# A change to a kernel

A Trainium2 kernel in raw Bass. Each change is traced through the code before it is run; then its result is given, and at the end why.

## The inputs

The reference program's inputs, by name, type and shape:

~~~text
L0_attn_x: float32 [2, 1024, 512]
L0_attn_wq: float32 [512, 512]
L0_attn_wk: float32 [512, 512]
L0_attn_wv: float32 [512, 512]
L0_attn_wo: float32 [512, 512]
L0_ffn_W_base: float32 [512, 512]
L0_ffn_b_base: float32 [512]
L0_ffn_W_router: float32 [8, 512]
L0_ffn_A_stack: float32 [8, 16, 512]
L0_ffn_B_stack: float32 [8, 512, 16]
~~~

## The kernel

This version passes the check below. Parts that the changes do not touch are left out, as marked.

~~~python
from contextlib import ExitStack
import numpy as np
import concourse.bass as bass
from concourse import mybir
F32 = mybir.dt.float32
F32R = mybir.dt.float32r
BF16 = mybir.dt.bfloat16
U32 = mybir.dt.uint32
ACT = mybir.ActivationFunctionType
ALU = mybir.AluOpType
AX = mybir.AxisListType
P = 128
B, S, D = 2, 1024, 512
H, HD = 32, 16
E, R = 8, 16
ER = E * R
KT = D // P
CHUNK = 512
CHUNKS = S // CHUNK
TPC = CHUNK // P
NCH = B * CHUNKS
QH = 4
NG = H // QH
ROUNDS = B * NG
GW = QH * HD
TT = S // P
PARTS = 3
SLOTS = 6
KROWS = SLOTS * HD
MROWS = KROWS + 2
THETA = 10000.0
EPS = 1e-5
SCALE = float(HD) ** -0.5
LORA_SCALE = 32.0 / R
MASKED = -1e30
RING = 3
FLIGHT = 2
PC = 4
TILES = B * TT
K_WEIGHTS, V_WEIGHTS = 1, 3
STATS_AT = 0
WEIGHT_TURNS = KT + 3
STAGED = 16 * (4 + KT)
def max_tasks():
    tasks = []
    for i in [*range(TPC, TT), *range(TPC)]:
        width = (i + 1) * P
        for part, w in enumerate([min(width, CHUNK)] + ([width - CHUNK] if width > CHUNK else [])):
            per = min(QH, CHUNK // w)
            per = 1 if per == 3 else per
            for h in range(0, QH, per):
                tasks.append((i, part, h, per, w))
    return tasks
def preln_block(nc, x, wq, wk, wv, wo, w_base, b_base, w_router, a_stack, b_stack, cos_t, sin_t, consts, out):
    tasks = max_tasks()
    NT = len(tasks)
    units = [(1, j) for j in range(TT)] + [(0, j) for j in range(TPC)]
    NU = len(units)
    assert NU % RING == 0 and NT % 2 == 0 and ROUNDS % RING == 1
    last_of = {1: TT - 1, 0: TPC - 1}
    width = [CHUNK - max(0, j - c * TPC) * P for c, j in units]
    pieces_of_work = [(u, k) for u in range(1, NU) for k in range(3)]
    spans = [width[u] if k < 2 else width[u - 1] for u, k in pieces_of_work]
    LATE = sum(t[0] >= TPC for t in tasks)
    FIRST = 2
    extras, given = {"begin": [*range(FIRST)]}, FIRST
    for k, piece in enumerate(pieces_of_work):
        upto = max(given, NT * sum(spans[:k + 1]) // sum(spans))
        here = []
        for f in range(given, upto):
            here.append(f)
            if f == LATE + 2:
                here.append("M1")
        if piece == (3, 2):
            here.append("R")
        given = upto
        extras[piece] = here
    extras["end"] = ["M0"]
    order = [e for here in extras.values() for e in here]
    turn_of = {e: k for k, e in enumerate(e for e in order if e != "R")}
    TURNS = len(turn_of)
    FIRST_TURNS = NT + 2
    BANKS = 3
    between = [("V", t) for t in range(TPC)] + [("W", g) for g in range(KT)]
    late_turns = [("W", g) for g in range(KT, WEIGHT_TURNS)]
    for f in range(NT):
        between.append(f)
        if f % 4 == 3 and late_turns:
            between.append(late_turns.pop(0))
        if f == LATE + 2:
            between.append("M1")
    between.append("M0")
    assert not late_turns
    ring_order = [e for e in between if not isinstance(e, tuple)]
    assert given == NT and RING % BANKS == 0
    with ExitStack() as ctx:
        def sb(name, shape, dt=F32):
            return ctx.enter_context(nc.sbuf_tensor(name, shape, dt))
        def sem(name):
            return ctx.enter_context(nc.semaphore(name))
        v_all = sb("v_all", [P, TT, ROUNDS * GW])
# ... lines 102 to 104 left out
        mask_k = sb("mask_k", [P, P], BF16)
        wo_hl = sb("wo_hl", [P, 2, KT, D], F32R)
        wb_hl = sb("wb_hl", [P, 2, KT, D], F32R)
        ar_hl = sb("ar_hl", [P, 2, KT, ER + E], F32R)
# ... lines 109 to 117 left out
        KB = 256
        def slicer(tensor):
            return lambda at, n: tensor[:, int(at * KB):int((at + n) * KB)]
        with ExitStack() as stage:
            def own(name, shape, dt=F32):
                return stage.enter_context(nc.sbuf_tensor(name, shape, dt))
            w_hl = own("w_hl", [P, 2, 3, KT, D], F32R)
            xT_hl = own("xT_hl", [P, 2, 2, KT, CHUNK], F32R)
            region = slicer(own("arena1", [P, 44 * KB]))
        xin = region(0, 8).rearrange("p (t d) -> p t d", t=TPC)
# ... lines 128 to 132 left out
        with ExitStack() as stage:
            region = slicer(stage.enter_context(nc.sbuf_tensor("arena2", [P, 124 * KB], F32)))
# ... lines 135 to 140 left out
        att = region(92, 32).rearrange("p (k n) -> p k n", k=KT * B)
        wo_st = region(8, 8).rearrange("p (k n) -> p k n", k=KT)
        a_st = region(32, 2)
        b_st = region(34, 2).rearrange("p (o e r) -> p o e r", o=KT, e=E)
        r_st = region(36, 2)[0:E]
        with ExitStack() as stage:
            stage.enter_context(nc.sbuf_tensor("last_slot", [P, 8 * KB], F32))
            at_hl = stage.enter_context(nc.sbuf_tensor("at_hl", [P, FLIGHT, 2, KT, P], F32R))
            xnT_hl = stage.enter_context(nc.sbuf_tensor("xnT_hl", [P, FLIGHT, 2, KT, P], F32R))
            hT_hl = stage.enter_context(nc.sbuf_tensor("hT_hl", [P, FLIGHT, 2, P], F32R))
            region = slicer(stage.enter_context(nc.sbuf_tensor("arena3", [P, 17 * KB], F32)))
# ... lines 152 to 154 left out
        ps = ctx.enter_context(nc.psum_tensor("ps", [P, 8, 512], F32))
        outs = nc.dram_tensor("outs", [ROUNDS, QH, 2 * HD, S], F32).ap()
        recs = nc.dram_tensor("recs", [ROUNDS, QH, S], F32).ap()
        pieces = nc.dram_tensor("pieces", [2, PARTS, ROUNDS, QH, HD, S], BF16).ap()
# ... lines 159 to 174 left out
        comb1 = small[:, 240:272].rearrange("p (u n) -> p u n", u=4)
        consts_loaded, staged_wb, staged = sem("consts_loaded"), sem("staged_wb"), sem("staged")
        weights_loaded = [sem(f"weights_loaded{w}") for w in range(3)]
        wh_ready, wl_ready, wl_ready_pool = sem("wh_ready"), sem("wl_ready"), sem("wl_ready_pool")
        xh_ready, wth_ready, tr_high = sem("xh_ready"), sem("wth_ready"), sem("tr_high")
        tables_loaded = [sem(f"tables_loaded{c}") for c in range(CHUNKS)]
        x_loaded = sem("x_loaded")
# ... lines 182 to 186 left out
        dve_step = sem("dve_step")
        tp_ready, xT_ready = sem("tp_ready"), sem("xT_ready")
        qk_ready, qf_ready = sem("qk_ready"), sem("qf_ready")
        v_ready, v_copied = sem("v_ready"), sem("v_copied")
        t1_ready, ro_ready, p1_ready, r1_ready, p2_ready, p3_ready = (
# ... lines 192 to 212 left out
        TP, QK = (0, 1), (2, 3, 4, 5)
        def v_bank(k, t):
            return 2 if k == NCH - 1 and t == TPC - 1 else (7, 6)[t % 2]
        KS_BANK, RING_BANK, O_BANK = 0, 4, 7
        BASE, WO_BANK, XT_BANK, HT_BANK, AR_BANK = 0, 2, 4, 5, 6
        MAXIMA_DONE = BANKS + FIRST_TURNS + (ROUNDS - 1) * TURNS
        PV_DONE = RING + ROUNDS * NU
        PERIOD = 2 * RING
        LOOPED = (ROUNDS - 1 - RING) // PERIOD * PERIOD
        assert LOOPED == 2 * PERIOD
        def tile_of(n):
            return n % NG // 2 * B + n // NG
        def looped_tile(i, u):
            return i * (tile_of(PERIOD + u) - tile_of(u)) + tile_of(u)
        def turn(n, e):
            if isinstance(n, int) and n == -1:
                return ring_order.index(e)
            return n * TURNS + (FIRST_TURNS + turn_of[e])
        def ring_bank(n, s, e):
            if isinstance(n, int):
                return RING_BANK + turn(n, e) % BANKS
            return RING_BANK + (FIRST_TURNS + s * TURNS + turn_of[e]) % BANKS
        def all_steps(eng, step, after={}):
            for t in range(FLIGHT):
                step(t, t)
                if t in after:
                    after[t]()
            with eng.Fori(0, (TILES - 2 * FLIGHT) // FLIGHT) as i:
                for u in range(FLIGHT):
                    step(i * FLIGHT + FLIGHT + u, u)
            for t in range(TILES - FLIGHT, TILES + 2):
                step(t, t % FLIGHT)
        def has(t, ahead):
            return not isinstance(t, int) or 0 <= t + ahead < TILES
        def att_tile(t):
            return att.rearrange("p (k b) n -> p k (b n)", b=B)[:, :, bass.ds(t * P, P)]
        def weight_turn(g):
            bank = ps[:, TP[g % 2]]
            if g < KT:
                return wb_hl[:, :, g], bank
            if g == KT:
                return ar_hl[:, :, :, 0:ER], bank.rearrange("p (k n) -> p k n", k=KT)
            if g == KT + 1:
                return ar_hl[:, :, :, ER:ER + E], bank[:, 0:KT * E].rearrange("p (k n) -> p k n", k=KT)
            return bt_hl[:], bank
        def alone(eng):
            eng.sem_inc(carried, 1)
# ... lines 260 to 262 left out
        def _(sp):
# ... lines 264 to 276 left out
            def load_round(n, s):
                for qk, dst, use in ((0, qs, (0, 0, 0, 1, 1, 2)), (1, ks, (0, 1, 2, 0, 1, 0))):
                    for slot, part in enumerate(use):
                        src = pieces[qk, part].rearrange("n h d t -> d n h t")[:, bass.ds(n, 1)].rearrange("d n h t -> d (n h) t")
                        if qk == 0:
                            src = src.rearrange("d h (c t) -> d c h t", c=CHUNKS)
                        sp.dma_start(dst[HD * slot:HD * (slot + 1), s], src).then_inc(stack_loaded[s], 16)
            def next_x(k):
                if k <= NCH:
                    sp.wait_ge(tp_ready, TPC * k)
                if k < NCH:
                    sp.dma_start(xin, xrows[k]).then_inc(x_loaded, 16)
                elif k == NCH:
                    sp.dma_start(wb_st, w_base.rearrange("(o p) n -> p o n", p=P)).then_inc(staged_wb, 16)
            next_x(1)
            for k in range(NCH):
                b, c = k // CHUNKS, k % CHUNKS
                for m in range(2 * KT):
                    t = 2 * KT * k + m
                    if k == NCH - 1 and m == 2 * KT - 2:
                        sp.wait_ge(qk_ready, NCH * 2 * KT)
                        load_round(0, 0)
                    sp.wait_ge(p3_ready, 2 + t + 1)
# ... lines 300 to 302 left out
                next_x(k + 2)
            sp.dma_start(a_st, a_stack.rearrange("e r n -> (e r) n")).then_inc(staged, 16)
            sp.dma_start(r_st, w_router).then_inc(staged, 16)
            for o in range(KT):
                sp.dma_start(b_st[:, o], b_stack[:, o * P:(o + 1) * P, :].rearrange("e p r -> p e r")).then_inc(staged, 16)
            sp.dma_start(wo_st, wo.rearrange("(k p) n -> p k n", p=P)).then_inc(staged, 16)
            sp.dma_start(bias[:], b_base.partition_broadcast(P)).then_inc(staged, 16)
            def load_rows(n, s, c):
                sp.wait_ge(bank_emptied, BANKS + turn(n - 1, ("M0", "M1")[c]) + 1)
                for a in range(2):
                    sp.dma_start(qs[KROWS + a:KROWS + a + 1, s, c].rearrange("p h (i t) -> p (h i) t", t=P),
                                 mrow[0:QH * TPC, c, a, :]).then_inc(rows_loaded[c], 16)
            def store_outputs(n, cc):
                sp.wait_ge(o_copied, 2 * n + cc + 2)
                alone(sp)
                c = CHUNKS - 1 - cc
                dst = outs[bass.ds(n, 1), :, :, c * CHUNK:(c + 1) * CHUNK].rearrange("n h r q -> (n h r) q")
                sp.dma_start(dst, ot[:, cc]).then_inc(ot_stored[cc], 16)
            def load_outputs(n, tile, half):
                sp.wait_ge(divided, n + 1)
                alone(sp)
                for cc in range(CHUNKS):
                    sp.wait_ge(ot_stored[cc], 16 * (n + 2))
                alone(sp)
                src = outs[bass.ds(n, 1)]
                dst = att[half * GW:(half + 1) * GW, bass.ds(tile, 1)].rearrange("p o n -> p (o n)")
                sp.dma_start(dst, src[:, :, 0:HD].rearrange("n h d q -> (n h) d q")).then_inc(att_loaded[half], 16)
                sp.wait_ge(rec_ready, n + 1)
                alone(sp)
                sp.dma_start(rc[:], src[:, :, HD].rearrange("n h (x w) -> (n h) x w", x=P // QH)).then_inc(dens_loaded, 16)
            def spread_reciprocals(n, half):
                sp.wait_ge(rec_ready, n + 2)
                alone(sp)
                flat = recs[bass.ds(n, 1)].rearrange("n h q -> (n h) q")
                sp.dma_start(flat.rearrange("h (x w) -> h x w", x=P // QH), rc[:]).then_inc(rec_stored, 16)
                sp.wait_ge(rec_stored, 16 * (n + 1))
                alone(sp)
                src = flat.unsqueeze(1).broadcast_to([QH, HD, S])
                sp.dma_start(rcb[half * GW:(half + 1) * GW], src).then_inc(rcb_loaded[half], 16)
            def sp_round(n, u, tile, load=True):
                load_rows(n + 1, (u + 1) % RING, 1)
                store_outputs(n, 0)
                load_rows(n + 1, (u + 1) % RING, 0)
                store_outputs(n, 1)
                load_outputs(n, tile, u % 2)
                if load:
                    sp.wait_ge(pv_done, RING + NU * (n + 1))
                    load_round(n + RING, u % RING)
                spread_reciprocals(n, u % 2)
            for s in range(PC):
                sp.wait_ge(stored[s], 16 * (1 + NCH * 2 * KT // PC))
            sp.wait_ge(v_copied, 2 + TPC * NCH)
            sp.wait_ge(wt_copied, WEIGHT_TURNS)
            sp.wait_ge(wo_low, 1)
            load_round(1, 1)
# ... lines 358 to 384 left out
        def _(pool):
            nc.gpsimd.memset(mhalf, -0.5).then_inc(half_ready, 1)
            pool.sem_inc(p3_ready, 2)
            nc.gpsimd.memset(rc[:], 1.0).then_inc(dens_loaded, 16)
            pool.sem_inc(divided, 2)
            pool.wait_ge(half_ready, 1)
            def low_weights(w):
                pool.wait_ge(wh_ready, w + 1)
                nc.gpsimd.tensor_tensor(w_hl[:, 1, w], w_raw[:, w], w_hl[:, 0, w].bitcast(F32), ALU.subtract).then_inc(
                    wl_ready_pool, 1)
            def rstd_of(k):
                pool.wait_ge(aggr_done, k + 1)
                nc.gpsimd.tensor_scalar(veps, mv[:, :, 1], EPS, 1.0, ALU.add, ALU.mult).then_inc(eps_added, 1)
                pool.wait_ge(eps_added, k + 1)
                nc.gpsimd.tensor_tensor(rstd, veps, mhalf, ALU.pow).then_inc(rstd_ready, 1)
            rstd_of(0)
            for k in range(NCH):
                c = k % CHUNKS
                if k + 1 < NCH:
                    rstd_of(k + 1)
                pool.wait_ge(tables_loaded[c], 32)
                for m in range(2 * KT + 2):
                    t = k * 2 * KT + m
                    if m < 2 * KT:
                        pool.wait_ge(qf_ready, t + 1)
                        pool.wait_ge(r1_ready, t + 1)
                        nc.gpsimd.tensor_tensor(ro[:, m % 2], qf[:, m % 2], cs[:, 0, c * CHUNK:(c + 1) * CHUNK],
                                                ALU.mult).then_inc(t1_ready, 1)
                    if m >= 2:
                        pool.wait_ge(p2_ready, t - 1)
                        v = (m - 2) % PC
                        nc.gpsimd.tensor_tensor(pc[:, v, 2], r1[:, m % 2], pc[:, v, 1], ALU.subtract).then_inc(p3_ready, 1)
                    if k == 0 and m in (K_WEIGHTS, V_WEIGHTS):
                        low_weights(1 if m == K_WEIGHTS else 2)
            pool.wait_ge(qk_ready, NCH * 2 * KT)
            pool.wait_ge(p3_ready, 2 + NCH * 2 * KT)
            nc.gpsimd.memset(ks[KROWS:MROWS, 0], 1.0).then_inc(ones_set, 1)
            pool.wait_ge(ones_set, 1)
            pool.wait_ge(wth_ready, 2)
            nc.gpsimd.tensor_tensor(wo_hl[:, 1], wo_st, wo_hl[:, 0].bitcast(F32), ALU.subtract).then_inc(wo_low, 1)
            pool.wait_ge(wt_copied, KT)
            pool.wait_ge(v_copied, 2 + TPC * NCH)
            nc.gpsimd.memset(vs[:, :, :, :, HD:2 * HD], 1.0).then_inc(ones_set, 1)
            def gather_v(n, s):
                src = v_all[:, :, bass.ds(n * GW, GW)].rearrange("p j (h d) -> p j h d", h=QH)
                nc.gpsimd.tensor_copy(vs[:, s, :, :, 0:HD], src).then_inc(vs_ready, 1)
            def divide(n, tile, half):
                pool.wait_ge(att_loaded[half], (n - half) * 8 + 16)
                pool.wait_ge(rcb_loaded[half], (n - half) * 8 + 16)
                pool.wait_ge(divided, n + 2)
                rows = slice(half * GW, (half + 1) * GW)
                a = att[rows, bass.ds(tile, 1)].rearrange("p o n -> p (o n)")
                nc.gpsimd.tensor_tensor(a, a, rcb[rows], ALU.mult).then_inc(divided, 1)
            def pool_round(n, u, tile, gather=True):
                if gather:
                    pool.wait_ge(pv_done, RING + NU * (n + 1))
                    pool.wait_ge(divided, n + 2)
                    gather_v(n + RING, u % RING)
                pool.wait_ge(vs_ready, n + RING + 1 if gather else ROUNDS)
                divide(n, tile, u % 2)
            for n in range(RING):
                gather_v(n, n)
            pool.wait_ge(vs_ready, RING)
            pool.wait_ge(wt_copied, WEIGHT_TURNS)
            nc.gpsimd.memset(ks[KROWS:MROWS, 1:RING], 1.0).then_inc(ones_set, 1)
            pool.wait_ge(ones_set, 3)
# ... lines 451 to 455 left out
            def divide_last():
                pool.wait_ge(x1b_ready, FLIGHT + FLIGHT)
                divide(ROUNDS - 1, tile_of(ROUNDS - 1), (ROUNDS - 1) % 2)
                pool.wait_ge(divided, 2 + ROUNDS)
                pool.sem_inc(tiles_there, TT)
            def low_att(t, u):
                pool.wait_ge(ath_ready, t + 1)
                nc.gpsimd.tensor_tensor(at_hl[:, u, 1], att_tile(t), at_hl[:, u, 0].bitcast(F32), ALU.subtract).then_inc(
                    atl_ready, 1)
            def pool_step(t, u):
                if has(t, 1):
                    low_att(t + 1, (u + 1) % FLIGHT)
                if has(t, 0):
                    pool.wait_ge(aggr3, t + 1)
                    alone(pool)
                    nc.gpsimd.tensor_scalar(veps[:, u:u + 1], mv[:, u, 1:2], EPS, 1.0, ALU.add, ALU.mult).then_inc(eps3, 1)
                    pool.wait_ge(eps3, t + 1)
                    nc.gpsimd.tensor_tensor(rstd[:, u:u + 1], veps[:, u:u + 1], mhalf[:, 0:1], ALU.pow).then_inc(rstd3, 1)
                    pool.wait_ge(y_read, t + 1)
                    nc.gpsimd.tensor_tensor(x1b[:, u], x1[:, u], bias[:], ALU.add).then_inc(x1b_ready, 1)
# ... lines 476 to 481 left out
        def _(act):
            act.sem_inc(v_copied, 2)
            def high_weights(w):
                act.wait_ge(weights_loaded[w], 16)
                nc.scalar.copy(w_hl[:, 0, w], w_raw[:, w]).then_inc(wh_ready, 1)
            def high_x(k, t):
                act.wait_ge(tp_ready, k * TPC + t + 1)
                nc.scalar.copy(xT_hl[:, k % 2, 0, :, t * P:(t + 1) * P],
                               ps[:, TP[t % 2]].rearrange("p (k n) -> p k n", k=KT)).then_inc(xh_ready, 1)
            def copy_v(k, t):
                act.wait_ge(v_ready, k * TPC + t + 1)
                nc.scalar.copy(v_all[:, k % CHUNKS * TPC + t, k // CHUNKS * D:(k // CHUNKS + 1) * D], ps[:, v_bank(k, t)]).then_inc(
                    v_copied, 1)
            high_weights(0)
            for t in range(TPC):
                high_x(0, t)
            for k in range(NCH):
                for m in range(2 * KT + 2):
                    t = k * 2 * KT + m
                    if m < 2 * KT:
                        act.wait_ge(qk_ready, t + 1)
                        nc.scalar.copy(qf[:, m % 2], ps[:, QK[m % 4]]).then_inc(qf_ready, 1)
                    if 1 <= m <= 2 * KT:
                        v = (m - 1) % PC
                        act.wait_ge(ro_ready, t)
                        act.wait_ge(stored[v], 16 + 16 * (k * (2 * KT // PC) + (m - 1) // PC))
                        nc.scalar.copy(pc[:, v, 0], ro[:, (m - 1) % 2]).then_inc(p1_ready, 1)
                    if m >= 2:
                        act.wait_ge(r1_ready, t + 1)
                        nc.scalar.copy(pc[:, (m - 2) % PC, 1], r1[:, m % 2]).then_inc(p2_ready, 1)
                    if k == 0 and m in (K_WEIGHTS, V_WEIGHTS):
                        high_weights(1 if m == K_WEIGHTS else 2)
                if k + 1 < NCH:
                    copy_v(k, 0)
                    copy_v(k, 1)
                    high_x(k + 1, 0)
                    high_x(k + 1, 1)
                    copy_v(k, 2)
                    high_x(k + 1, 2)
                    high_x(k + 1, 3)
                    copy_v(k, 3)
            for e in between:
                if e in range(NT) or e in ("M1", "M0"):
                    continue
                kind, g = e
                if kind == "V":
                    copy_v(NCH - 1, g)
                else:
                    act.wait_ge(wt_ready, g + 1)
                    dst, src = weight_turn(g)
                    nc.scalar.copy(dst[:, 0], src).then_inc(wth_ready, 1)
                if e == ("W", 0):
                    act.wait_ge(staged, STAGED)
                    nc.scalar.copy(wo_hl[:, 0], wo_st).then_inc(wth_ready, 1)
            def exps(n, u, slot):
                c, j = units[u]
                w = CHUNK - max(0, j - c * TPC) * P
                for hp in range(2):
                    act.wait_ge(k_scores, 2 * NU * n + 2 * u + hp + 1)
                    if hp == 0:
                        act.wait_ge(pv_done, NU * n + u + 1)
                    nc.scalar.activation(pr[:, slot, 2 * hp:2 * hp + 2, 0:w], ps[:, KS_BANK + 2 * hp:KS_BANK + 2 * hp + 2, 0:w],
                                         ACT.Exp, scale=SCALE).then_inc(exp_done, 1)
            def copy_output(n, cc, done):
                act.wait_ge(pv_done, RING + NU * n + done)
                act.wait_ge(ot_stored[cc], 16 * (n + 1))
                nc.scalar.copy(ot[:, cc], ps[:, O_BANK]).then_inc(o_copied, 1)
            def act_round(n):
                for u in range(1, NU):
                    exps(n, u, u % RING)
                    if u == TT:
                        copy_output(n, 0, TT)
                if not (isinstance(n, int) and n == ROUNDS - 1):
                    exps(n + 1, 0, 0)
                copy_output(n, 1, NU)
            def high_att(t, u):
                act.wait_ge(tiles_there, t + 1)
                nc.scalar.copy(at_hl[:, u, 0], att_tile(t)).then_inc(ath_ready, 1)
            act.sem_inc(exp_done, 2)
            act.sem_inc(o_copied, 1)
            exps(0, 0, 0)
            with act.Fori(0, (ROUNDS - 1) // RING) as i:
                for u in range(RING):
                    act_round(i * RING + u)
            act_round(ROUNDS - 1)
            def act_step(t, u):
                w = (u + 1) % FLIGHT
                if has(t, 1):
                    if not (isinstance(t, int) and t == 0):
                        act.wait_ge(wo_ready, t)
                    high_att(t + 1, w)
                if has(t, -2):
                    act.wait_ge(hT_ready, t - 1)
                    nc.scalar.copy(hT_hl[:, u, 0], ps[:, HT_BANK, 0:P]).then_inc(hh_ready, 1)
                if has(t, -1):
                    act.wait_ge(gap_ready, t)
                    nc.scalar.activation(ex[:, w:w + 1], gap[:, w:w + 1], ACT.Exp).then_inc(ex_ready, 1)
                if has(t, 0):
                    act.wait_ge(xnT_ready, t + 1)
                    nc.scalar.copy(xnT_hl[:, u, 0], ps[:, XT_BANK].rearrange("p (k n) -> p k n", k=KT)).then_inc(xnh_ready, 1)
            high_att(0, 0)
            all_steps(act, act_step)
        @block.vector
        def _(dve):
            steps = [0]
            def link(ins, base):
                steps[0] += 1
                ins.then_inc(dve_step, 1)
                dve.wait_ge(dve_step, base + steps[0])
            dve.sem_inc(r1_ready, 2)
            swap = [l ^ 1 for l in range(32)]
            def moments_of(k):
                dve.wait_ge(x_loaded, 16 * (k + 1))
                for t in range(TPC):
                    nc.vector.bn_stats(stats[:, t], xin[:, t]).then_inc(stats_done, 1)
                for t in range(TPC):
                    dve.wait_ge(stats_done, k * TPC + t + 1)
                    last = nc.vector.bn_aggr(mv[:, t], stats[:, t])
                last.then_inc(aggr_done, 1)
            def normal_of(k):
                dve.wait_ge(rstd_ready, k + 1)
                for t in range(TPC):
                    nc.vector.tensor_scalar(xin[:, t], xin[:, t], mv[:, t, 0:1], rstd[:, t:t + 1],
                                            ALU.subtract, ALU.mult).then_inc(xn_ready, 1)
            def low_x(k):
                for t in range(TPC):
                    dve.wait_ge(xh_ready, k * TPC + t + 1)
                    cols = slice(t * P, (t + 1) * P)
                    nc.vector.tensor_tensor(xT_hl[:, k % 2, 1, :, cols], ps[:, TP[t % 2]].rearrange("p (k n) -> p k n", k=KT),
                                            xT_hl[:, k % 2, 0, :, cols].bitcast(F32), ALU.subtract).then_inc(xT_ready, 1)
            moments_of(0)
            dve.wait_ge(consts_loaded, 16)
            nc.vector.tensor_copy(ident_b[:], ident)
            nc.vector.tensor_copy(mask_q[:], cst[:, P:2 * P])
            nc.vector.tensor_copy(mask_k[:], cst[:, 2 * P:3 * P]).then_inc(consts_ready, 1)
            normal_of(0)
            dve.wait_ge(wh_ready, 1)
            nc.vector.tensor_tensor(w_hl[:, 1, 0], w_raw[:, 0], w_hl[:, 0, 0].bitcast(F32), ALU.subtract).then_inc(wl_ready, 1)
            low_x(0)
            for k in range(NCH):
                c = k % CHUNKS
                if k + 1 < NCH:
                    moments_of(k + 1)
                dve.wait_ge(tables_loaded[c], 32)
                for m in range(2 * KT + 1):
                    t = k * 2 * KT + m
                    s = m % 2
                    if m < 2 * KT:
                        dve.wait_ge(qf_ready, t + 1)
                        link(nc.vector.stream_shuffle(sw[:, s], qf[:, s], swap), 0)
                        link(nc.vector.tensor_tensor(sw[:, s], sw[:, s], cs[:, 1, c * CHUNK:(c + 1) * CHUNK], ALU.mult), 0)
                        dve.wait_ge(t1_ready, t + 1)
                        nc.vector.tensor_tensor(ro[:, s], ro[:, s], sw[:, s], ALU.add).then_inc(ro_ready, 1)
                    if m >= 1:
                        v = (m - 1) % 2
                        dve.wait_ge(p1_ready, t)
                        dve.wait_ge(p3_ready, t)
                        nc.vector.tensor_tensor(r1[:, v], ro[:, v], pc[:, (m - 1) % PC, 0], ALU.subtract).then_inc(r1_ready, 1)
                    if k + 1 < NCH and m == STATS_AT:
                        normal_of(k + 1)
                if k + 1 < NCH:
                    low_x(k + 1)
            base2 = steps[0]
            steps[0] = 0
            dve.sem_inc(bank_emptied, BANKS)
            def maximum(n, s, e):
                i, part, h, per, w = tasks[e]
                dve.wait_ge(bank_filled, turn(n, e) + 1)
                src = ps[:, ring_bank(n, s, e), 0:per * w].rearrange("p (h n) -> p h n", h=per)
                if i < TPC:
                    nc.vector.tensor_reduce(nm[:, 0, h:h + per, i], src, AX.X, ALU.max, negate=True).then_inc(bank_emptied, 1)
                else:
                    nc.vector.tensor_reduce(mxp[:, h:h + per, i - TPC, part], src, AX.X, ALU.max).then_inc(bank_emptied, 1)
                    if e == LATE - 1:
                        dve.wait_ge(bank_emptied, BANKS + turn(n, e) + 1)
                        nc.vector.tensor_reduce(nm[:, 1], mxp[:], AX.X, ALU.max, negate=True).then_inc(nm_ready, 1)
            def split_rows(n, s, e, m):
                c = ("M0", "M1").index(e)
                dve.wait_ge(bank_filled, turn(n, e) + 1)
                if not (isinstance(m, int) and m == 0):
                    dve.wait_ge(rows_loaded[c], m * 32)
                rows = ps[0:QH * TPC, ring_bank(n, s, e), 0:P]
                nc.vector.tensor_copy(mrow[0:QH * TPC, c, 0], rows).then_inc(m1_ready, 1)
                dve.wait_ge(m1_ready, 2 * m + 2 - c)
                nc.vector.tensor_tensor(mrow[0:QH * TPC, c, 1], rows, mrow[0:QH * TPC, c, 0], ALU.subtract).then_inc(
                    bank_emptied, 1)
            def reciprocals(n):
                dve.wait_ge(dens_loaded, 16 * (n + 2))
                alone(dve)
                nc.vector.reciprocal(rc[:], rc[:]).then_inc(rec_ready, 1)
            for e in between:
                if e in ("M1", "M0"):
                    split_rows(-1, -1, e, 0)
                elif e in range(NT):
                    maximum(-1, -1, e)
                elif e[0] == "W":
                    g = e[1]
                    dve.wait_ge(wth_ready, g + 1 + (g > 0))
                    dst, src = weight_turn(g)
                    nc.vector.tensor_tensor(dst[:, 1], src, dst[:, 0].bitcast(F32), ALU.subtract).then_inc(wt_copied, 1)
            with dve.Fori(0, (ROUNDS - 1) // RING) as i:
                for u in range(RING):
                    n = i * RING + u
                    for e in order:
                        if e in ("M1", "M0"):
                            split_rows(n, u, e, n + 1)
                        elif e == "R":
                            reciprocals(n - 1)
                        else:
                            maximum(n, u, e)
            dve.sem_inc(x1_ready, FLIGHT)
            dve.sem_inc(h_ready, FLIGHT)
            dve.sem_inc(y_read, FLIGHT)
            reciprocals(ROUNDS - 2)
            dve.wait_ge(xr_loaded, 16)
            dve.wait_ge(staged, STAGED)
            def moments(t, u, base):
                dve.wait_ge(x1b_ready, t + 1)
                dve.wait_ge(wo_ready, t + 1)
                nc.vector.tensor_tensor(x1[:, u], ps[:, WO_BANK + u], residual(t), ALU.add).then_inc(x1_ready, 1)
                dve.wait_ge(x1_ready, FLIGHT + t + 1)
                link(nc.vector.bn_stats(stats[:, u], x1[:, u]), base)
                alone(dve)
                nc.vector.bn_aggr(mv[:, u], stats[:, u]).then_inc(aggr3, 1)
            def residual(t):
                return xrf[:, t * D:(t + 1) * D] if isinstance(t, int) else xrf[:, bass.ds(t * D, D)]
            def top_two(t, u, base):
                dve.wait_ge(ar_ready, t + 1)
                link(nc.vector.tensor_copy(lg[:, u], ps[:, AR_BANK + u, ER:ER + E]), base)
                alone(dve)
                link(nc.vector.max(top[:, u], lg[:, u]), base)
                nc.vector.tensor_tensor(gap[:, u:u + 1], top[:, u, 1:2], top[:, u, 0:1], ALU.subtract).then_inc(gap_ready, 1)
                link(nc.vector.max_index(topi[:, u], top[:, u], lg[:, u]), base)
                link(nc.vector.tensor_copy(idxf[:, u], topi[:, u, 0:2]), base)
            def weigh(t, u, base):
                dve.wait_ge(ex_ready, t + 1)
                link(nc.vector.tensor_scalar(den[:, u:u + 1], ex[:, u:u + 1], 1.0, 1.0 / LORA_SCALE, ALU.add, ALU.mult), base)
                link(nc.vector.reciprocal(w0[:, u:u + 1], den[:, u:u + 1]), base)
                link(nc.vector.tensor_tensor(w1[:, u:u + 1], w0[:, u:u + 1], ex[:, u:u + 1], ALU.mult), base)
                link(nc.vector.tensor_scalar(comb0[:, u], iota, idxf[:, u, 0:1], w0[:, u:u + 1], ALU.is_equal, ALU.mult), base)
                link(nc.vector.tensor_scalar(comb1[:, u], iota, idxf[:, u, 1:2], w1[:, u:u + 1], ALU.is_equal, ALU.mult), base)
                link(nc.vector.tensor_tensor(comb[:, u], comb0[:, u], comb1[:, u], ALU.add), base)
                nc.vector.tensor_tensor(h3[:, u].rearrange("p (e r) -> p e r", e=E),
                                        ps[:, AR_BANK + u, 0:ER].rearrange("p (e r) -> p e r", e=E),
                                        comb[:, u].unsqueeze(2).broadcast_to([P, E, R]), ALU.mult).then_inc(h_ready, 1)
            LINKS = (1, 3 + 1, 6)
            def dve_step_of(t, u):
                w = (u + 1) % FLIGHT
                steps[0] = 0
                first = isinstance(t, int) and t == 0
                base = base2 if first else t * sum(LINKS) + (base2 + LINKS[0] - sum(LINKS))
                if has(t, 0):
                    moments(t, u, base)
                if has(t, -2):
                    dve.wait_ge(hh_ready, t - 1)
                    nc.vector.tensor_tensor(hT_hl[:, u, 1], ps[:, HT_BANK, 0:P], hT_hl[:, u, 0].bitcast(F32), ALU.subtract).then_inc(
                        hl_ready, 1)
                if has(t, -1):
                    top_two(t - 1, w, base)
                if has(t, 0):
                    dve.wait_ge(rstd3, t + 1)
                    nc.vector.tensor_scalar(xn[:, u], x1[:, u], mv[:, u, 0:1], rstd[:, u:u + 1],
                                            ALU.subtract, ALU.mult).then_inc(xn3, 1)
                if has(t, -1):
                    weigh(t - 1, w, base)
# ... lines 747 to 751 left out
                if has(t, 0):
                    dve.wait_ge(xnh_ready, t + 1)
                    nc.vector.tensor_tensor(xnT_hl[:, u, 1], ps[:, XT_BANK].rearrange("p (k n) -> p k n", k=KT),
                                            xnT_hl[:, u, 0].bitcast(F32), ALU.subtract).then_inc(xnl_ready, 1)
            def stored_before(t, u):
                return (t - u) * (16 // FLIGHT)
            all_steps(dve, dve_step_of, {0: lambda: reciprocals(ROUNDS - 1)})
        @block.tensor
        def _(pe):
            mm, tr = nc.tensor.matmul, nc.tensor.transpose
            pe.wait_ge(consts_loaded, 16)
            def three_products(out_ap, stationary, moving, first, last_of_group):
                for p, (a, b) in enumerate(((0, 0), (0, 1), (1, 0))):
                    done = mm(out_ap, stationary(a), moving(b), start=first and p == 0, stop=last_of_group and p == 2)
                return done
            def transpose_x(k, t):
                pe.wait_ge(xn_ready, k * TPC + t + 1)
                if k * TPC + t >= 2:
                    pe.wait_ge(xT_ready, k * TPC + t - 1)
                for kt in range(KT):
                    last = tr(ps[:, TP[t % 2], kt * P:(kt + 1) * P], xin[:, t, kt * P:(kt + 1) * P], ident)
                last.then_inc(tp_ready, 1)
            def project_v(k, t):
                pe.wait_ge(v_copied, k * TPC + t + 1)
                for kt in range(KT):
                    last = three_products(ps[:, v_bank(k, t)], lambda a: xT_hl[:, k % 2, a, kt, t * P:(t + 1) * P],
                                          lambda a: w_hl[:, a, 2, kt], kt == 0, kt == KT - 1)
                last.then_inc(v_ready, 1)
            for t in range(TPC):
                transpose_x(0, t)
            for k in range(NCH):
                pe.wait_ge(xT_ready, k * TPC + TPC)
                for m in range(2 * KT):
                    if k == 0 and m == 0:
                        pe.wait_ge(wl_ready, 1)
                    if k == 0 and m == KT:
                        pe.wait_ge(wl_ready_pool, 1)
                    if k > 0 or m >= 4:
                        pe.wait_ge(qf_ready, k * 2 * KT + m - 3)
                    for kt in range(KT):
                        last = three_products(ps[:, QK[m % 4]],
                                              lambda a: w_hl[:, a, m // KT, kt, (m % KT) * P:(m % KT + 1) * P],
                                              lambda a: xT_hl[:, k % 2, a, kt], kt == 0, kt == KT - 1)
                    last.then_inc(qk_ready, 1)
                if k == 0:
                    pe.wait_ge(wl_ready_pool, 2)
                if k + 1 < NCH:
                    project_v(k, 0)
                    project_v(k, 1)
                    transpose_x(k + 1, 0)
                    transpose_x(k + 1, 1)
                    project_v(k, 2)
                    transpose_x(k + 1, 2)
                    transpose_x(k + 1, 3)
                    project_v(k, 3)
            def transpose_weights(g):
                if g == 0:
                    pe.wait_ge(staged_wb, 16)
                if g == KT:
                    pe.wait_ge(staged, STAGED)
                if g >= 2:
                    pe.wait_ge(wt_copied, g - 1)
                bank = ps[:, TP[g % 2]]
                for o in range(KT):
                    if g < KT:
                        last = tr(bank[:, o * P:(o + 1) * P], wb_st[:, o, g * P:(g + 1) * P], ident)
                    elif g == KT:
                        last = tr(bank[:, o * P:(o + 1) * P], a_st[:, o * P:(o + 1) * P], ident)
                    elif g == KT + 1:
                        last = tr(bank[:, o * E:(o + 1) * E], r_st[:, o * P:(o + 1) * P], cst[0:E, 0:E])
                    else:
                        last = tr(bank[:, o * P:(o + 1) * P], b_st[:, o].rearrange("p e r -> p (e r)"), ident)
                last.then_inc(wt_ready, 1)
# ... lines 825 to 846 left out
            def times_v(n, s, u):
                c, j = units[u]
                q0 = max(0, j - c * TPC) * P
                pe.wait_ge(exp_done, 2 + 2 * NU * n + 2 * u + 2)
                if u == 0:
                    pe.wait_ge(vs_ready, n + 1)
                if j == 0:
                    pe.wait_ge(o_copied, 2 * n + (u > 0) + 1)
                for h in range(QH):
                    last = mm(ps[2 * HD * h:2 * HD * (h + 1), O_BANK, q0:CHUNK], vs[:, s, j, h], pr[:, u % RING, h, 0:CHUNK - q0],
                              start=j == 0, stop=j == last_of[c])
                last.then_inc(pv_done, 1)
            def key_scores(n, s, u, hp):
                c, j = units[u]
                q0 = CHUNK - width[u]
                pe.wait_ge(exp_done, 2 * NU * n + 2 * u + hp + 1)
                for h in (2 * hp, 2 * hp + 1):
                    diagonal = j >= c * TPC
                    o = ps[:, KS_BANK + h]
                    last = mm(o[:, 0:width[u]], ks[0:MROWS, s, h, j * P:(j + 1) * P], qs[0:MROWS, s, c, h, q0:CHUNK],
                              start=True, stop=not diagonal)
                    if diagonal:
                        last = mm(o[:, 0:P], ident_b[:], mask_k[:], start=False, stop=True)
                last.then_inc(k_scores, 1)
            def first_scores(n, s):
                pe.wait_ge(rows_loaded[1], 32 * n + 32)
                for hp in range(2):
                    key_scores(n, s, 0, hp)
            def pe_round(n, s, following=True):
# ... lines 876 to 881 left out
                for u in range(1, NU):
                    if u == TT:
                        pe.wait_ge(rows_loaded[0], 32 * n + 32)
                    for k in range(3):
# ... lines 886 to 889 left out
                        for e in extras[u, k]:
                            if following and e != "R":
                                extra(n, s, e)
                if following:
# ... lines 894 to 898 left out
            pe.sem_inc(pv_done, RING)
            for e in between:
                if e in range(NT) or e in ("M1", "M0"):
                    if e == 0:
                        pe.wait_ge(stack_loaded[0], 16 * 2 * SLOTS)
                        pe.wait_ge(qf_ready, NCH * 2 * KT)
                        pe.wait_ge(v_copied, NCH * TPC)
                    extra(-1, -1, e)
                elif e[0] == "V":
                    project_v(NCH - 1, e[1])
                else:
                    transpose_weights(e[1])
            pe.wait_ge(ones_set, 1)
            pe.wait_ge(wt_copied, WEIGHT_TURNS)
            pe.wait_ge(v_copied, 2 + NCH * TPC)
            first_scores(0, 0)
            with pe.Fori(0, (ROUNDS - 1) // RING) as i:
# ... lines 916 to 919 left out
            def pe_step(t, u):
                w = (u + 1) % FLIGHT
                if isinstance(t, int) and t == 1:
                    pe.wait_ge(o_copied, 1 + 2 * ROUNDS)
                if has(t, 0):
                    pe.wait_ge(atl_ready, t + 1)
                    pe.wait_ge(x1_ready, t + 1)
                    for kt in range(KT):
                        last = three_products(ps[:, WO_BANK + u], lambda a: at_hl[:, u, a, kt], lambda a: wo_hl[:, a, kt],
                                              kt == 0, kt == KT - 1)
                    last.then_inc(wo_ready, 1)
# ... lines 931 to 953 left out
_INS = ['L0_attn_x', 'L0_attn_wq', 'L0_attn_wk', 'L0_attn_wv', 'L0_attn_wo', 'L0_ffn_W_base', 'L0_ffn_b_base',
        'L0_ffn_W_router', 'L0_ffn_A_stack', 'L0_ffn_B_stack']
def _shape_constants():
# ... lines 957 to 967 left out
    consts[:, 3 * P:] = np.arange(E)
    return {"cos_t": cos_t, "sin_t": sin_t, "consts": consts}
def kernel(**inputs):
    import concourse.bacc as bacc
    from concourse.bass_utils import run_bass_kernel_spmd
    nc = bacc.Bacc("TRN2", target_bir_lowering=False, num_devices=1)
    arrays = {f"in_{name}": np.ascontiguousarray(inputs[name]) for name in _INS}
    arrays.update(_shape_constants())
    args = [nc.dram_tensor(n, a.shape, mybir.dt.from_np(a.dtype), kind="ExternalInput").ap() for n, a in arrays.items()]
    args.append(nc.dram_tensor("out", (B, S, D), F32, kind="ExternalOutput").ap())
    preln_block(nc, *args)
    r = run_bass_kernel_spmd(nc, [arrays], core_ids=[0])
    return r.results[0]["out"]
~~~

## The check

Each version is built for the chip and then run in the instruction-level simulator with its race detector on. The run must end, and the outputs must be finite and agree with the reference within bounds. A version can fail by a data race, a semaphore race, a deadlock, NaN or inf, wrong values, a read of memory that it has not written, or a refusal by the build. The simulator fills memory that was never written with NaN and refuses most reads of bytes that still belong to an earlier tile.

## Change 1, to the kernel above

~~~diff
--- before.py
+++ after.py
@@ -38,7 +38,6 @@
 PC = 4
 TILES = B * TT
 K_WEIGHTS, V_WEIGHTS = 1, 3
-STATS_AT = 0
 WEIGHT_TURNS = KT + 3
 STAGED = 16 * (4 + KT)
 def max_tasks():
@@ -81,7 +80,15 @@
     TURNS = len(turn_of)
     FIRST_TURNS = NT + 2
     BANKS = 3
-    between = [("V", t) for t in range(TPC)] + [("W", g) for g in range(KT)]
+    def plan(k):
+        if k == 0:
+            return [("QK", 0), ("moments", 0), ("QK", 1), ("QK", 2), ("normal", 0), ("QK", 3), ("QK", 4), ("QK", 5), ("V", 0), ("QK", 6),
+                    ("V", 1), ("QK", 7), ("T", 0), ("T", 1), ("V", 2), ("T", 2), ("T", 3), ("V", 3)]
+        if k == NCH - 1:
+            return [("QK", 0), ("QK", 1), ("V", 0), ("QK", 2), ("QK", 3), ("V", 1), ("QK", 4), ("QK", 5), ("QK", 6), ("QK", 7)]
+        return [("QK", 0), ("QK", 1), ("V", 0), ("moments", 0), ("QK", 2), ("QK", 3), ("normal", 0), ("V", 1), ("QK", 4), ("QK", 5), ("T", 0), ("T", 1),
+                ("V", 2), ("QK", 6), ("QK", 7), ("T", 2), ("T", 3), ("V", 3)]
+    between = [("V", t) for t in range(TPC // 2, TPC)] + [("W", g) for g in range(KT)]
     late_turns = [("W", g) for g in range(KT, WEIGHT_TURNS)]
     for f in range(NT):
         between.append(f)
@@ -400,10 +407,12 @@
             rstd_of(0)
             for k in range(NCH):
                 c = k % CHUNKS
-                if k + 1 < NCH:
-                    rstd_of(k + 1)
                 pool.wait_ge(tables_loaded[c], 32)
-                for m in range(2 * KT + 2):
+                for kind, m in plan(k) + [("QK", 2 * KT), ("QK", 2 * KT + 1)]:
+                    if kind == "moments":
+                        rstd_of(k + 1)
+                    if kind != "QK":
+                        continue
                     t = k * 2 * KT + m
                     if m < 2 * KT:
                         pool.wait_ge(qf_ready, t + 1)
@@ -420,7 +429,7 @@
             pool.wait_ge(p3_ready, 2 + NCH * 2 * KT)
             nc.gpsimd.memset(ks[KROWS:MROWS, 0], 1.0).then_inc(ones_set, 1)
             pool.wait_ge(ones_set, 1)
-            pool.wait_ge(wth_ready, 2)
+            pool.wait_ge(wth_ready, WEIGHT_TURNS + 1)
             nc.gpsimd.tensor_tensor(wo_hl[:, 1], wo_st, wo_hl[:, 0].bitcast(F32), ALU.subtract).then_inc(wo_low, 1)
             pool.wait_ge(wt_copied, KT)
             pool.wait_ge(v_copied, 2 + TPC * NCH)
@@ -496,7 +505,13 @@
             for t in range(TPC):
                 high_x(0, t)
             for k in range(NCH):
-                for m in range(2 * KT + 2):
+                for kind, m in plan(k) + [("QK", 2 * KT), ("QK", 2 * KT + 1)]:
+                    if kind == "V":
+                        copy_v(k, m)
+                    if kind == "T":
+                        high_x(k + 1, m)
+                    if kind != "QK":
+                        continue
                     t = k * 2 * KT + m
                     if m < 2 * KT:
                         act.wait_ge(qk_ready, t + 1)
@@ -511,15 +526,6 @@
                         nc.scalar.copy(pc[:, (m - 2) % PC, 1], r1[:, m % 2]).then_inc(p2_ready, 1)
                     if k == 0 and m in (K_WEIGHTS, V_WEIGHTS):
                         high_weights(1 if m == K_WEIGHTS else 2)
-                if k + 1 < NCH:
-                    copy_v(k, 0)
-                    copy_v(k, 1)
-                    high_x(k + 1, 0)
-                    high_x(k + 1, 1)
-                    copy_v(k, 2)
-                    high_x(k + 1, 2)
-                    high_x(k + 1, 3)
-                    copy_v(k, 3)
             for e in between:
                 if e in range(NT) or e in ("M1", "M0"):
                     continue
@@ -530,9 +536,7 @@
                     act.wait_ge(wt_ready, g + 1)
                     dst, src = weight_turn(g)
                     nc.scalar.copy(dst[:, 0], src).then_inc(wth_ready, 1)
-                if e == ("W", 0):
-                    act.wait_ge(staged, STAGED)
-                    nc.scalar.copy(wo_hl[:, 0], wo_st).then_inc(wth_ready, 1)
+            nc.scalar.copy(wo_hl[:, 0], wo_st).then_inc(wth_ready, 1)
             def exps(n, u, slot):
                 c, j = units[u]
                 w = CHUNK - max(0, j - c * TPC) * P
@@ -603,12 +607,11 @@
                 for t in range(TPC):
                     nc.vector.tensor_scalar(xin[:, t], xin[:, t], mv[:, t, 0:1], rstd[:, t:t + 1],
                                             ALU.subtract, ALU.mult).then_inc(xn_ready, 1)
-            def low_x(k):
-                for t in range(TPC):
-                    dve.wait_ge(xh_ready, k * TPC + t + 1)
-                    cols = slice(t * P, (t + 1) * P)
-                    nc.vector.tensor_tensor(xT_hl[:, k % 2, 1, :, cols], ps[:, TP[t % 2]].rearrange("p (k n) -> p k n", k=KT),
-                                            xT_hl[:, k % 2, 0, :, cols].bitcast(F32), ALU.subtract).then_inc(xT_ready, 1)
+            def low_x(k, t):
+                dve.wait_ge(xh_ready, k * TPC + t + 1)
+                cols = slice(t * P, (t + 1) * P)
+                nc.vector.tensor_tensor(xT_hl[:, k % 2, 1, :, cols], ps[:, TP[t % 2]].rearrange("p (k n) -> p k n", k=KT),
+                                        xT_hl[:, k % 2, 0, :, cols].bitcast(F32), ALU.subtract).then_inc(xT_ready, 1)
             moments_of(0)
             dve.wait_ge(consts_loaded, 16)
             nc.vector.tensor_copy(ident_b[:], ident)
@@ -617,13 +620,20 @@
             normal_of(0)
             dve.wait_ge(wh_ready, 1)
             nc.vector.tensor_tensor(w_hl[:, 1, 0], w_raw[:, 0], w_hl[:, 0, 0].bitcast(F32), ALU.subtract).then_inc(wl_ready, 1)
-            low_x(0)
+            for t in range(TPC):
+                low_x(0, t)
             for k in range(NCH):
                 c = k % CHUNKS
-                if k + 1 < NCH:
-                    moments_of(k + 1)
                 dve.wait_ge(tables_loaded[c], 32)
-                for m in range(2 * KT + 1):
+                for kind, m in plan(k) + [("QK", 2 * KT)]:
+                    if kind == "moments":
+                        moments_of(k + 1)
+                    if kind == "normal":
+                        normal_of(k + 1)
+                    if kind == "T":
+                        low_x(k + 1, m)
+                    if kind != "QK":
+                        continue
                     t = k * 2 * KT + m
                     s = m % 2
                     if m < 2 * KT:
@@ -637,10 +647,6 @@
                         dve.wait_ge(p1_ready, t)
                         dve.wait_ge(p3_ready, t)
                         nc.vector.tensor_tensor(r1[:, v], ro[:, v], pc[:, (m - 1) % PC, 0], ALU.subtract).then_inc(r1_ready, 1)
-                    if k + 1 < NCH and m == STATS_AT:
-                        normal_of(k + 1)
-                if k + 1 < NCH:
-                    low_x(k + 1)
             base2 = steps[0]
             steps[0] = 0
             dve.sem_inc(bank_emptied, BANKS)
@@ -676,7 +682,7 @@
                     maximum(-1, -1, e)
                 elif e[0] == "W":
                     g = e[1]
-                    dve.wait_ge(wth_ready, g + 1 + (g > 0))
+                    dve.wait_ge(wth_ready, g + 1)
                     dst, src = weight_turn(g)
                     nc.vector.tensor_tensor(dst[:, 1], src, dst[:, 0].bitcast(F32), ALU.subtract).then_inc(wt_copied, 1)
             with dve.Fori(0, (ROUNDS - 1) // RING) as i:
@@ -781,7 +787,15 @@
                 transpose_x(0, t)
             for k in range(NCH):
                 pe.wait_ge(xT_ready, k * TPC + TPC)
-                for m in range(2 * KT):
+                for kind, m in plan(k):
+                    if kind == "V":
+                        if (k, m) == (0, 0):
+                            pe.wait_ge(wl_ready_pool, 2)
+                        project_v(k, m)
+                    if kind == "T":
+                        transpose_x(k + 1, m)
+                    if kind != "QK":
+                        continue
                     if k == 0 and m == 0:
                         pe.wait_ge(wl_ready, 1)
                     if k == 0 and m == KT:
@@ -793,17 +807,6 @@
                                               lambda a: w_hl[:, a, m // KT, kt, (m % KT) * P:(m % KT + 1) * P],
                                               lambda a: xT_hl[:, k % 2, a, kt], kt == 0, kt == KT - 1)
                     last.then_inc(qk_ready, 1)
-                if k == 0:
-                    pe.wait_ge(wl_ready_pool, 2)
-                if k + 1 < NCH:
-                    project_v(k, 0)
-                    project_v(k, 1)
-                    transpose_x(k + 1, 0)
-                    transpose_x(k + 1, 1)
-                    project_v(k, 2)
-                    transpose_x(k + 1, 2)
-                    transpose_x(k + 1, 3)
-                    project_v(k, 3)
             def transpose_weights(g):
                 if g == 0:
                     pe.wait_ge(staged_wb, 16)
~~~

### Trace

1. The hunks, in order.
   - `STATS_AT` is dropped.
   - `plan(k)` is added, and `between` now opens with `("V", 2)`, `("V", 3)` instead of four V entries.
   - Pool: `rstd_of(k + 1)` moves to the "moments" entry. The wo_hl low wait rises from `wth_ready` 2 to `WEIGHT_TURNS + 1` = 8.
   - ACT: `copy_v` and `high_x` move among the QK steps. The wo_hl high copy moves after the `between` loop and loses its `staged` wait.
   - DVE: `low_x` takes one t; moments, normal and low_x follow the plan. The W wait becomes `g + 1`.
   - PE: `project_v` and `transpose_x` move among the QK groups. The wait `wl_ready_pool` 2 sits at (0, 0).
   - Touched: PSUM banks 0, 1 (TP), 2–5 (QK), 6, 7 and 2 (V); xin, mv, rstd, xT_hl, v_all, wo_hl; v_copied, qf_ready, wth_ready, tp_ready, xT_ready.

2. Is each piece of work still issued exactly once? For k = 0 the plan lists QK 0–7, V 0–3 and T 0–3. The middle plan, for k = 1 and 2, lists the same. For k = 3 it has QK 0–7 with V0 and V1, and `between` adds V2 and V3. ACT's `between` loop takes the same two V entries. v_copied ends at 2 + 16 = 18, the value `2 + TPC * NCH` that SP, Pool and PE wait for. The names STATS_AT and low_x(k) have no printed user left. The counts agree.

3. Moments and normal. For k = 0 DVE runs QK 0, `moments_of(1)`, QK 1, QK 2, `normal_of(1)`. Pool runs QK 0, `rstd_of(1)`, QK 1. `x_loaded` 32 comes from SP's `next_x(1)`, gated by tp_ready 4, which the first transposes supply. `aggr_done` 2 releases Pool, and rstd_ready 2 releases normal. Inside its QK 0 entry Pool waits only for qf 1 and the pre-incremented r1_ready. For k = 1, x comes from `next_x(2)`, after SP has p3 of all eight m; Pool issues those in its QK 8 and 9 of chunk 0, before its chunk 1. No circular wait appears.

4. Could the mixed order of T and QK deadlock? Middle trip, k = 1: PE runs QK 5, T0, T1, V2, QK 6. T0 is transpose_x(2, 0), waiting for xn_ready 9, which `normal_of(2)` gives after DVE's QK 3. ACT after QK 5 runs high_x(2, 0), high_x(2, 1), copy_v(1, 2). DVE after QK 5 runs low_x(2, 0), low_x(2, 1). ACT's QK 6 needs `ro_ready` and `r1_ready` from DVE at m = 5, already issued before T0. PE's T2 waits for xT_ready from low_x of T0, also earlier. The three orders are consistent, so this does not hang.

5. The first chunk's weights. V0 of k = 0 follows QK 5. wl_ready_pool 2 comes from Pool at m = 3, after ACT's `high_weights(2)` at its m = 3. PE's QK 4 and 5 wait for qf 1 and 2. That closes.

6. Is xT_hl overwritten early? high_x(k + 1) writes half (k + 1) % 2, last read by projections of chunk k − 1. ACT writes after tp_ready of a transpose that PE issues after all of those. MATMULs start and complete in program order, so the readers are done. The TP banks are guarded by `pe.wait_ge(xT_ready, k * TPC + t - 1)`, the low half being the last reader of the bank two transposes back.

7. wo_hl. The ACT copy no longer waits for `staged`. ACT has however waited for wt_ready 5 and above, and PE waited for `staged, STAGED` at g == KT before those transposes. So wo_st has landed. wth_ready is now 7 turns plus this copy, making 8, which Pool's wait names. DVE's `g + 1` matches the turn count, the extra copy being last. Pool's later wait delays wo_low; PE's ones_set 1 is already met by the memset above it. `extra` is left out, so its waits during the first tasks cannot be read here. Nothing printed closes a cycle.

8. V banks. `v_bank(k, t)` gives 7, 6, 7, 6, except that k = 3, t = 3 gives bank 2. For banks 7 and 6 the wait `k * TPC + t + 1` against an initial 2 means the copy two projections back is complete. Example: (1, 0) waits for 5, three copies, so copy_v(0, 2) has completed, which is bank 7. For these two banks the guard holds in the new order.

9. Bank 2 is different: it is also QK[0]. Which access used it last? For k = 3, m = 4 has `QK[m % 4]` = 2. PE writes the group, and ACT reads it in `nc.scalar.copy(qf[:, m % 2], ps[:, QK[m % 4]])`, raising qf_ready to 24 + 5 = 29. Then PE runs project_v(3, 3) into bank 2. What makes it wait for that read?

10. project_v(3, 3) waits for v_copied 3·4 + 3 + 1 = 16. That is 2 plus 14 copies: twelve from chunks 0–2, then copy_v(3, 0) and copy_v(3, 1). Before the change ACT issued copy_v(3, 1) in `between`, after its whole QK loop, so its count implied the m = 4 read. Now `plan(3)` is QK 0, QK 1, V0, QK 2, QK 3, V1, QK 4, and so on. ACT therefore issues copy_v(3, 1) before reading QK 4. Value 16 says nothing about qf 29.

11. Does another PE wait cover it? PE's last QK waits are `qf_ready, k*8 + m - 3`: m = 7 waits for 28, which is the copy of m = 3, bank 5. After QK 7 PE goes to `between`: project_v(3, 2) waits for v_copied 15, then project_v(3, 3) for 16. The wait `qf_ready, NCH * 2 * KT` = 32 stands at `e == 0`, after both. The wait for xT_ready 16 came before QK 0. So no printed wait on PE between QK 4 and V3 implies the read.

12. Correction to a possible escape: might PE's queue order save it? It orders PE's writes among themselves, not ACT's read. ACT must first pass m = 3's waits on ro_ready, stored and r1_ready, then V1, then copy m = 4, so it can lag while PE goes through QK 5–7 and V2. The Trainium skill's PSUM page says a TensorE write and a ScalarE read on one bank and quadrant must be kept apart by a semaphore; colliding accesses raise an error rather than stall. Here the very same 512 columns are involved, so even without a same-cycle collision the first matmul with start would replace scores not yet copied.

13. Remaining places: ring banks 4–6 at e == 0 wait for qf 32 and v_copied 16. V1's copy from bank 6 is the 14th, so it is covered; the QK reads of banks 4 and 5 are covered by 32. The xin overwrite by wb_st waits for tp_ready 16, after the last transposes. No further fault shows.

14. Weighing: deadlock, counts and weight staging close. One fault stands: ACT's bank-2 read for m = 4 of chunk 3 and PE's project_v(3, 3) write are unordered since copy_v(3, 1) moved ahead. It exists in the synchronisation graph on every schedule, though wrong values would need ACT to be late. The forecast is that the race detector reports a PSUM race on bank 2.

Verdict before the run: it fails with a data race (chance of passing: 7 in 100).

### Result

The version failed with a data race.

~~~text
PsumBankConflict: PSUM bank conflict (core 0): PE WRITE(ps) and the earlier Activation READ(ps) both use PSUM bank 2, partitions 0-31, and nothing orders them: the earlier instruction is Activation instruction #115 and engine PE is only synchronized with Activation instructions through #114.
Prior Instruction I-1784 : ACT TensorCopy wait:S[qk_ready]>=29 out=[dt.float32@arena1_set+4096:[[11264, 128], [1, 512]]] in=[dt.float32@ps_set+1024:[[4096, 128], [1, 512]]]  update:S[qf_ready]++1
Current Instruction I-4617 :  PE Matmult wait:S[v_copied]>=16 out=[dt.float32@ps_set+1024:[[4096, 128], [1, 512]]] in=[dt.float32r@w_hl_set+4096:[[12288, 128], [1, 512]], dt.float32r@xT_hl_set+4480:[[8192, 128], [1, 128]]] start_tensor_calc=True stop_tensor_calc=False tile_size=(128, 128) tile_position=(0, 0) 
~~~

## Trying a fix

Steps 9 to 11 found this. I-1784 is the copy of chunk 3, m = 4, released by `qk_ready` 29; I-4617 is `project_v(3, 3)`, waiting for `v_copied` 16. That wait reaches Activation #114, one short of the bank 2 read, #115. PE needs `qf_ready` 29.

~~~diff
--- before.py
+++ after.py
@@ -780,4 +780,6 @@
             def project_v(k, t):
                 pe.wait_ge(v_copied, k * TPC + t + 1)
+                if v_bank(k, t) in QK:
+                    pe.wait_ge(qf_ready, k * 2 * KT + KT + 1)
                 for kt in range(KT):
                     last = three_products(ps[:, v_bank(k, t)], lambda a: xT_hl[:, k % 2, a, kt, t * P:(t + 1) * P],
~~~

Only (3, 3) has its V bank in `QK`, so the wait is 24 + 4 + 1 = 29, raised by the very read in question. PE has issued all eight QK groups by then, and the ACT copy of m = 4 needs none of V2 or V3, so no cycle is added. `qf_ready` is raised by ACT alone, in order. The remaining risk is a hidden fault around the unprinted `extra` or the later `wo_low`. Chance of passing: 88 in 100.

The patched version passed the check.

The run confirms that `qf_ready` 29 closes the bank 2 conflict and that the later `wo_low` wait hides no fault this check finds; nothing was run on a chip. It is a cure: the wait is on the read itself, in the one V projection whose bank is in `QK`. The plan stays whole. The first matmul of `project_v(3, 3)` may no longer run beside that copy. The forecast's doubt about `extra` rested on left-out lines.

## Why change 1 failed

The rule is on the Trainium skill's PSUM page: a TensorE write and a ScalarE read of one bank and quadrant must be ordered by a semaphore.

Before the change ACT issued `copy_v(3, 1)` from `between`, after its whole QK loop, so the count of 14 copies implied the bank 2 read.

On a chip. By that page overlapping accesses raise `PSUM_COLLISION` and corrupt the read. A later read would find the key projection overwritten by the first matmul, the one with `start`. Not run.

The trace in hindsight. The forecast before the run was right, and steps 9 to 11 decided it.

Step 3 has one false phrase: "Pool issues those in its QK 8 and 9 of chunk 0". Pool issues the p3 of m in entry m + 2, so the eight come in entries 2 to 9, and only those of m = 6 and 7 in 8 and 9. Its conclusion is unaffected. Step 12 calls the bank's contents scores; for m = 4 they are a key projection, since `m // KT` is 1, and the argument is otherwise unchanged.

Step 7 left `extra` open. The patched version, with only the `qf_ready` wait added, passed, which settles the questions about deadlock, the weights and xT_hl for this check.

To carry over. When copies counted by one semaphore are moved earlier on their engine's queue, recheck each wait on that count for accesses it covered only because they were issued before those copies, especially where one PSUM bank serves two kinds of product.
